# Layer-norm statistics for the last FFN: 56 of the 64 tiles finished inside layer-1 attention, the last 8 left to the routing phase

A Trainium2 kernel in raw Bass, reviewed for correctness before it was run.

## The reference

~~~python
import numpy as np
import jax
import jax.numpy as jnp
def _softmax(x, axis=-1):
    return jax.nn.softmax(x, axis=axis)
def _gelu(x):
    return jax.nn.gelu(x, approximate=True)
def _silu(x):
    return jax.nn.silu(x)
def _sigmoid(x):
    return jax.nn.sigmoid(x)
def _layernorm(x, axis=-1, eps=1e-05):
    m = jnp.mean(x, axis=axis, keepdims=True)
    v = jnp.var(x, axis=axis, keepdims=True)
    return (x - m) / jnp.sqrt(v + eps)
def _scatter_add(tgt, idx, src, axis=0):
    return tgt.at[idx].add(src)
def _segment_sum(src, seg, n):
    return jax.ops.segment_sum(src, seg, n)
kernel_name = 'mk_xattn_ffn_d2_seqx_r8_bf7884'
def setup_inputs(seed: int=0):
    np.random.seed(seed)
    _w = jnp.asarray
    def _rec_inputs():
        import jax
        import jax.numpy as jnp
        _rk = jax.random.key(seed)
        x = 7.22e-05 + 1 * jax.random.normal(jax.random.fold_in(_rk, 1), (128, 64, 128), jnp.float32)
        _lenS = 64 - jax.random.randint(jax.random.fold_in(_rk, 7), (128,), 0, max(1, 64 // 4) + 1, jnp.int32)
        _lenS2 = 64 - jax.random.randint(jax.random.fold_in(_rk, 8), (128,), 0, max(1, 64 // 4) + 1, jnp.int32)
        _ctx_1024P = jax.random.normal(jax.random.fold_in(_rk, 11), (128, 16, 128), jnp.float32)
        _ctx_1024c = jax.random.dirichlet(jax.random.fold_in(_rk, 511), 0.3 * jnp.ones((16,), jnp.float32), (128, 64))
        _ctx_1024t = jnp.einsum('bsk,bkd->bsd', _ctx_1024c, _ctx_1024P)
        _ctx_1024t = _ctx_1024t * jax.lax.rsqrt(jnp.mean(jnp.square(_ctx_1024t)) + 1e-12) * 0.953939
        ctx_1024 = 4.13588e-05 + 0.999923 * (_ctx_1024t + 0.3 * jax.random.normal(jax.random.fold_in(_rk, 611), (128, 64, 128), jnp.float32))
        _validS = jnp.arange(64)[None, :] < _lenS[:, None]
        _validS2 = jnp.arange(64)[None, :] < _lenS2[:, None]
        _causal = jnp.tril(jnp.ones((64, 64), dtype=bool))
        mask_BxS2_ik0 = jnp.where(jnp.broadcast_to(_validS2[:, :], (128, 64)), 0, 1).astype(jnp.int32)
        mask_BxSxS2_bf1 = jnp.ones((128, 64, 64), dtype=bool)
        return (x, ctx_1024, mask_BxS2_ik0, mask_BxSxS2_bf1)
    x, ctx_1024, mask_BxS2_ik0, mask_BxSxS2_bf1 = _rec_inputs()
    def _L0_xattn_setup():
        import jax, jax.numpy as jnp
        import numpy as np
        import math
        B, S, HID, H = (4, 256, 128, 16)
        D = HID // H
        key = jax.random.key(seed)
        ks = jax.random.split(key, 13)
        xavier = lambda k: jax.random.normal(k, (HID, HID), jnp.float32) * math.sqrt(2.0 / (HID + HID))
        return {'q': jax.random.normal(ks[0], (B, S, HID), jnp.float32), 'k': jax.random.normal(ks[1], (B, S, HID), jnp.float32), 'v': jax.random.normal(ks[2], (B, S, HID), jnp.float32), 'padding_mask': jax.random.randint(ks[3], (B, S), 0, 2, jnp.int32), 'Wq': xavier(ks[4]), 'bq': jnp.zeros((HID,), jnp.float32), 'Wk': xavier(ks[5]), 'bk': jnp.zeros((HID,), jnp.float32), 'Wv': xavier(ks[6]), 'bv': jnp.zeros((HID,), jnp.float32), 'Wo': xavier(ks[7]), 'bo': jnp.zeros((HID,), jnp.float32), 'is_causal': 1}
    _L0_xattn_all = _L0_xattn_setup()
    _L0_xattn_in = {k: v for k, v in _L0_xattn_all.items() if k in ('Wq', 'bq', 'Wk', 'bk', 'Wv', 'bv', 'Wo', 'bo')}
    del _L0_xattn_all
    def _L0_ffn_setup():
        import jax, jax.numpy as jnp
        import numpy as np
        B, S, D, E, H = (2, 128, 128, 16, 256)
        TOP_K = 2
        TEMP = 1.0
        key = jax.random.key(seed)
        ks = jax.random.split(key, 4)
        sc_d = 1.0 / np.sqrt(D)
        sc_h = 1.0 / np.sqrt(H)
        return {'x': jax.random.normal(ks[0], (B, S, D), dtype=jnp.float32), 'Wr': jax.random.normal(ks[1], (D, E), dtype=jnp.float32) * sc_d, 'br': jnp.zeros((E,), dtype=jnp.float32), 'W1': jax.random.normal(ks[2], (E, D, H), dtype=jnp.float32) * sc_d, 'b1': jnp.zeros((E, H), dtype=jnp.float32), 'W2': jax.random.normal(ks[3], (E, H, D), dtype=jnp.float32) * sc_h, 'b2': jnp.zeros((E, D), dtype=jnp.float32)}
    _L0_ffn_all = _L0_ffn_setup()
    _L0_ffn_in = {k: v for k, v in _L0_ffn_all.items() if k in ('Wr', 'br', 'W1', 'b1', 'W2', 'b2')}
    del _L0_ffn_all
    def _L1_xattn_setup():
        import jax, jax.numpy as jnp
        import numpy as np
        DIM = 128
        HEAD_DIM = 64
        NUM_HEADS = DIM // HEAD_DIM
        SCALE = HEAD_DIM ** (-0.5)
        key = jax.random.key(seed)
        k_x, k_ctx, k_wq, k_wkv, k_wo = jax.random.split(key, 5)
        B, N, M = (2, 256, 256)
        x = jax.random.normal(k_x, (B, N, DIM), dtype=jnp.float32)
        context = jax.random.normal(k_ctx, (B, M, DIM), dtype=jnp.float32)
        mask = jnp.ones((B, N, M), dtype=bool)
        s = DIM ** (-0.5)
        Wq = jax.random.normal(k_wq, (DIM, DIM), dtype=jnp.float32) * s
        Wkv = jax.random.normal(k_wkv, (DIM, 2 * DIM), dtype=jnp.float32) * s
        Wo = jax.random.normal(k_wo, (DIM, DIM), dtype=jnp.float32) * s
        return {'x': x, 'context': context, 'mask': mask, 'Wq': Wq, 'Wkv': Wkv, 'Wo': Wo}
    _L1_xattn_all = _L1_xattn_setup()
    _L1_xattn_in = {k: v for k, v in _L1_xattn_all.items() if k in ('Wq', 'Wkv', 'Wo')}
    del _L1_xattn_all
    def _L1_ffn_setup():
        import jax, jax.numpy as jnp
        import numpy as np
        B, T, C, H, E = (1, 32, 128, 256, 8)
        STD = 0.02
        key = jax.random.key(seed)
        ks = jax.random.split(key, 8)
        f32 = jnp.float32
        return {'x': jax.random.normal(ks[0], (B, T, C), f32), 'up': jax.random.normal(ks[1], (E, H, C), f32) * STD, 'gate': jax.random.normal(ks[2], (E, H, C), f32) * STD, 'down': jax.random.normal(ks[3], (E, C, H), f32) * STD, 'router': jax.random.normal(ks[4], (E, C), f32) * STD, 'w_up_s': jax.random.normal(ks[5], (H, C), f32) * STD, 'w_gate_s': jax.random.normal(ks[6], (H, C), f32) * STD, 'w_down_s': jax.random.normal(ks[7], (C, H), f32) * STD}
    _L1_ffn_all = _L1_ffn_setup()
    _L1_ffn_in = {k: v for k, v in _L1_ffn_all.items() if k in ('up', 'gate', 'down', 'router', 'w_up_s', 'w_gate_s', 'w_down_s')}
    del _L1_ffn_all
    return {'x': x, 'ctx_1024': ctx_1024, 'mask_BxS2_ik0': mask_BxS2_ik0, 'mask_BxSxS2_bf1': mask_BxSxS2_bf1, 'L0_xattn_Wq': _L0_xattn_in['Wq'], 'L0_xattn_bq': _L0_xattn_in['bq'], 'L0_xattn_Wk': _L0_xattn_in['Wk'], 'L0_xattn_bk': _L0_xattn_in['bk'], 'L0_xattn_Wv': _L0_xattn_in['Wv'], 'L0_xattn_bv': _L0_xattn_in['bv'], 'L0_xattn_Wo': _L0_xattn_in['Wo'], 'L0_xattn_bo': _L0_xattn_in['bo'], 'L0_ffn_Wr': _L0_ffn_in['Wr'], 'L0_ffn_br': _L0_ffn_in['br'], 'L0_ffn_W1': _L0_ffn_in['W1'], 'L0_ffn_b1': _L0_ffn_in['b1'], 'L0_ffn_W2': _L0_ffn_in['W2'], 'L0_ffn_b2': _L0_ffn_in['b2'], 'L1_xattn_Wq': _L1_xattn_in['Wq'], 'L1_xattn_Wkv': _L1_xattn_in['Wkv'], 'L1_xattn_Wo': _L1_xattn_in['Wo'], 'L1_ffn_up': _L1_ffn_in['up'], 'L1_ffn_gate': _L1_ffn_in['gate'], 'L1_ffn_down': _L1_ffn_in['down'], 'L1_ffn_router': _L1_ffn_in['router'], 'L1_ffn_w_up_s': _L1_ffn_in['w_up_s'], 'L1_ffn_w_gate_s': _L1_ffn_in['w_gate_s'], 'L1_ffn_w_down_s': _L1_ffn_in['w_down_s']}
def reference(x, ctx_1024, mask_BxS2_ik0, mask_BxSxS2_bf1, L0_xattn_Wq, L0_xattn_bq, L0_xattn_Wk, L0_xattn_bk, L0_xattn_Wv, L0_xattn_bv, L0_xattn_Wo, L0_xattn_bo, L0_ffn_Wr, L0_ffn_br, L0_ffn_W1, L0_ffn_b1, L0_ffn_W2, L0_ffn_b2, L1_xattn_Wq, L1_xattn_Wkv, L1_xattn_Wo, L1_ffn_up, L1_ffn_gate, L1_ffn_down, L1_ffn_router, L1_ffn_w_up_s, L1_ffn_w_gate_s, L1_ffn_w_down_s):
    import jax
    import jax.numpy as jnp
    def _L0_xattn_ref(q, k, v, padding_mask, Wq, bq, Wk, bk, Wv, bv, Wo, bo, is_causal):
        import jax, jax.numpy as jnp
        import numpy as np
        import math
        B, S, HID, H = (4, 256, 128, 16)
        D = HID // H
        b, s, _ = q.shape
        proj = lambda x, W, bias: (x @ W.T + bias).reshape(b, s, H, D).transpose(0, 2, 1, 3)
        qh, kh, vh = (proj(q, Wq, bq), proj(k, Wk, bk), proj(v, Wv, bv))
        corr = jnp.einsum('bhqd,bhkd->bhqk', qh, kh) / math.sqrt(D)
        corr = jnp.where(padding_mask[:, None, :, None] == 0, jnp.float32(-1000000000.0), corr)
        if is_causal:
            tri = jnp.triu(jnp.ones((s, s), bool), k=1)
            corr = jnp.where(tri[None, None], -jnp.inf, corr)
        prob = jax.nn.softmax(corr, axis=-1)
        hidden = jnp.einsum('bhqk,bhkd->bhqd', prob, vh)
        hidden = hidden.transpose(0, 2, 1, 3).reshape(b, s, H * D)
        return hidden @ Wo.T + bo
    def _L0_ffn_ref(x, Wr, br, W1, b1, W2, b2):
        import jax, jax.numpy as jnp
        import numpy as np
        B, S, D, E, H = (2, 128, 128, 16, 256)
        TOP_K = 2
        TEMP = 1.0
        token_shape = x.shape[:-1]
        d = x.shape[-1]
        xt = x.reshape(-1, d)
        T = xt.shape[0]
        logits = (xt @ Wr + br) / TEMP
        probs = jax.nn.softmax(logits, axis=-1)
        w, idx = jax.lax.top_k(probs, TOP_K)
        w = w / jnp.clip(jnp.sum(w, axis=-1, keepdims=True), 1e-09)
        comb = jnp.zeros((T, E), dtype=xt.dtype)
        comb = comb.at[jnp.arange(T)[:, None], idx].add(w)
        h = jax.nn.gelu(jnp.einsum('td,edh->teh', xt, W1) + b1, approximate=False)
        o = jnp.einsum('teh,eho->teo', h, W2) + b2
        y = jnp.einsum('teo,te->to', o, comb)
        y = xt + y
        return y.reshape(*token_shape, d)
    def _L1_xattn_ref(x, context, mask, Wq, Wkv, Wo):
        import jax, jax.numpy as jnp
        import numpy as np
        DIM = 128
        HEAD_DIM = 64
        NUM_HEADS = DIM // HEAD_DIM
        SCALE = HEAD_DIM ** (-0.5)
        B, N, C = x.shape
        M = context.shape[1]
        H, D = (NUM_HEADS, HEAD_DIM)
        q = (x @ Wq).reshape(B, N, H, D).transpose(0, 2, 1, 3)
        kv = (context @ Wkv).reshape(B, M, 2, H, D).transpose(2, 0, 3, 1, 4)
        k, v = (kv[0], kv[1])
        attn = jnp.einsum('bhnd,bhmd->bhnm', q, k) * SCALE
        attn = jnp.where(mask[:, None, :, :], attn, -jnp.inf)
        attn = jax.nn.softmax(attn, axis=-1)
        out = jnp.einsum('bhnm,bhmd->bhnd', attn, v)
        out = out.transpose(0, 2, 1, 3).reshape(B, N, C)
        return out @ Wo
    def _L1_ffn_ref(x, up, gate, down, router, w_up_s, w_gate_s, w_down_s):
        import jax, jax.numpy as jnp
        import numpy as np
        B, T, C, H, E = (1, 32, 128, 256, 8)
        STD = 0.02
        b, t, c = x.shape
        x_ = x.reshape(b * t, c)
        logits = x_ @ router.T
        idx = jnp.argmax(logits, axis=-1)
        onehot = jax.nn.one_hot(idx, router.shape[0], dtype=x.dtype)
        u = jnp.einsum('bc,ehc->ebh', x_, up)
        g = jnp.einsum('bc,ehc->ebh', x_, gate)
        h = jax.nn.silu(g) * u
        ye = jnp.einsum('ebh,ech->ebc', h, down)
        y = jnp.einsum('ebc,be->bc', ye, onehot)
        ys = jax.nn.silu(x_ @ w_gate_s.T) * (x_ @ w_up_s.T) @ w_down_s.T
        return (y + ys).reshape(b, t, c)
    x = x + _L0_xattn_ref(_layernorm(x, axis=-1), ctx_1024, ctx_1024, mask_BxS2_ik0, L0_xattn_Wq, L0_xattn_bq, L0_xattn_Wk, L0_xattn_bk, L0_xattn_Wv, L0_xattn_bv, L0_xattn_Wo, L0_xattn_bo, 1)
    x = x + _L0_ffn_ref(_layernorm(x, axis=-1), L0_ffn_Wr, L0_ffn_br, L0_ffn_W1, L0_ffn_b1, L0_ffn_W2, L0_ffn_b2)
    x = x + _L1_xattn_ref(_layernorm(x, axis=-1), ctx_1024, mask_BxSxS2_bf1, L1_xattn_Wq, L1_xattn_Wkv, L1_xattn_Wo)
    x = x + _L1_ffn_ref(_layernorm(x, axis=-1), L1_ffn_up, L1_ffn_gate, L1_ffn_down, L1_ffn_router, L1_ffn_w_up_s, L1_ffn_w_gate_s, L1_ffn_w_down_s)
    return x
_drawn_inputs = setup_inputs
def setup_inputs(seed=0):
    import zlib
    import numpy as np
    out = dict(_drawn_inputs(seed))
    spreads = {'L0_xattn_bq': (0.0, 0.597),
     'L0_xattn_bk': (0.0, 0.8),
     'L0_xattn_bv': (0.0, 0.1),
     'L0_xattn_bo': (0.0, 0.1),
     'L0_ffn_br': (0.0, 0.1),
     'L0_ffn_b1': (0.0, 0.368),
     'L0_ffn_b2': (0.0, 0.1)}
    factors = {'L1_ffn_up': 8.0,
     'L1_ffn_gate': 8.0,
     'L1_ffn_down': 8.0,
     'L1_ffn_router': 8.0,
     'L1_ffn_w_up_s': 8.0,
     'L1_ffn_w_gate_s': 8.0,
     'L1_ffn_w_down_s': 8.0}
    for name, (base, spread) in spreads.items():
        noise = np.random.default_rng([zlib.crc32(name.encode()), seed]).standard_normal(out[name].shape)
        drawn = base * np.exp(spread * noise) if base else spread * noise
        out[name] = jnp.asarray(drawn.astype(out[name].dtype))
    for name, factor in factors.items():
        out[name] = (out[name] * factor).astype(out[name].dtype)
    return out
~~~

## The kernel before

This version passed the check below.

Parts that the change does not touch are left out, as marked.

~~~python
from contextlib import ExitStack
import concourse.bass as bass
from concourse import mybir
F32 = mybir.dt.float32
BF16 = mybir.dt.bfloat16
I32 = mybir.dt.int32
U32 = mybir.dt.uint32
U8 = mybir.dt.uint8
ALU = mybir.AluOpType
ACT = mybir.ActivationFunctionType
AX = mybir.AxisListType
P = 128
B, S, C = 128, 64, 128
TILES = B * S // P
GROUPS = TILES // 2
GT = 2 * P
EPS = 1e-5
BIG = -1e30
LEVEL = 2.0 ** -67
H0, D0 = 16, 8
PAIRS = H0 // 2
STRIPS = 4
PER = H0 // STRIPS
H1, D1 = 2, 64
E0, E1, FF = 16, 8, 256
HALVES = FF // P
SLOT = 2 * P
LEAD = 2
FINAL_ROW = 2 * C + 16
X_CHUNKS = 4
# ... lines 31 to 43 left out
def opening(nc, A, R):
    n = TILES // X_CHUNKS
    with ExitStack() as ctx:
        sem = lambda name: R.semaphore(nc, "op_" + name)
# ... lines 48 to 51 left out
        bvs = ctx.enter_context(nc.sbuf_tensor("op_bvs", [P, P], F32))
        warm = ctx.enter_context(nc.sbuf_tensor("op_warm", [P, 1], F32))
        ps_b = ctx.enter_context(nc.psum_tensor("op_ps_b", [P, 512], F32))
        D = Deviations(nc, ctx, R, "n0", 0, n)
# ... lines 56 to 64 left out
        def _(sp):
            for c in range(X_CHUNKS):
                tiles = slice(c * n, (c + 1) * n)
                if c == 1:
                    sp.wait_ge(w_loaded, 16 * len(first))
                sp.dma_start(R.x[:, tiles, :], R.xd[:, tiles, :]).then_inc(R.x_loaded[c], 16)
            for place, data in later:
                sp.dma_start(place, data).then_inc(R.later_loaded, 16)
        @block.scalar
        def _(act):
            for place, data in first:
                act.dma_start(place, data).then_inc(w_loaded, 16)
            act.wait_ge(made, 3)
            act.activation(warm[:, :], R.eps[:, 0:1], ACT.Sqrt)
            D.on_scalar(act)
        @block.gpsimd
        def _(pool):
            def chained(n, instruction):
                instruction.then_inc(made, 1)
                pool.wait_ge(made, n)
            chained(1, pool.memset(R.ident[:, :], 0.0))
            chained(2, pool.affine_select(out=R.ident[:, :], in_=R.ident[:, :], compare_op=ALU.not_equal, fill=1.0,
# ... lines 87 to 113 left out
        def _(dve):
            dve.wait_ge(R.x_loaded[0], 16)
            for t in range(n):
                dve.bn_stats(R.stats[:, t, :], R.x[:, t, :]).then_inc(st_done, 1)
            dve.wait_ge(st_done, n)
            D.first_half(dve)
            dve.wait_ge(w_loaded, 16 * len(first))
            dve.tensor_copy(bvs[:, :], R.bv[:, 0:1].broadcast_to([P, P])).then_inc(spread_ready, 1)
            D.second_half(dve)
            dve.tensor_scalar(R.sharp[:, :], R.pad_i[:, :], 0, D0 ** -0.5, ALU.not_equal, ALU.mult).then_inc(sharp_made, 1)
            dve.wait_ge(made, 2)
            heads = R.ident[:, :].rearrange("p (s j d) -> p j s d", s=STRIPS, d=D0)
            dve.tensor_reduce(R.own[:, :], heads, AX.XY, ALU.add).then_inc(own_ready, 1)
            dve.wait_ge(sharp_made, 1)
            dve.tensor_scalar(R.sharp[:, :], R.sharp[:, :], LEVEL, None, ALU.max).then_inc(sharp_made, 1)
            dve.wait_ge(bias_done, 1)
            dve.tensor_tensor(R.bo[:, :, :], ps_b[:, 0:P].rearrange("p (a c) -> p a c", a=1).broadcast_to([P, 2, C]),
                              R.bo[:, :, :], ALU.add)
            dve.wait_ge(own_ready, 1)
            dve.tensor_scalar(R.own_bk[:, :], R.own[:, :], R.bk[:, 0:1], None, ALU.mult).then_inc(own_ready, 1)
class Deviations:
    def __init__(self, nc, ctx, R, tag, first, last):
        sem = lambda name: R.semaphore(nc, f"{tag}_{name}")
        self.R, self.tiles = R, slice(first, last)
        self.half = ctx.enter_context(nc.sbuf_tensor(tag + "_half", [P, last - first], F32))
        self.link, self.var_done, self.sd_done, self.ready = sem("link"), sem("var_done"), sem("sd_done"), sem("rstd_ready")
    def first_half(self, dve):
        R, half, link, t = self.R, self.half, self.link, self.tiles
        mean = lambda k: R.stats[:, t, 3 * k + 1]
        m2 = lambda k: R.stats[:, t, 3 * k + 2]
        dve.tensor_tensor(R.mean[:, t], mean(0), mean(1), ALU.add).then_inc(link, 1)
        dve.tensor_tensor(half[:, :], mean(0), mean(1), ALU.subtract).then_inc(link, 1)
        dve.tensor_tensor(R.rstd[:, t], m2(0), m2(1), ALU.add).then_inc(link, 1)
        dve.wait_ge(link, 3)
        dve.tensor_scalar(R.mean[:, t], R.mean[:, t], 0.5, None, ALU.mult).then_inc(link, 1)
        dve.tensor_tensor(half[:, :], half[:, :], half[:, :], ALU.mult).then_inc(link, 1)
        dve.tensor_scalar(R.rstd[:, t], R.rstd[:, t], 1.0 / C, None, ALU.mult).then_inc(link, 1)
        dve.wait_ge(link, 6)
        dve.scalar_tensor_tensor(R.rstd[:, t], half[:, :], 0.25, R.rstd[:, t], ALU.mult, ALU.add).then_inc(self.var_done, 1)
    def second_half(self, dve):
        R, t = self.R, self.tiles
        dve.wait_ge(self.sd_done, 1)
        dve.reciprocal(R.rstd[:, t], R.rstd[:, t]).then_inc(self.ready, 1)
        dve.wait_ge(self.ready, 1)
    def on_scalar(self, act):
        t = self.tiles
        act.wait_ge(self.var_done, 1)
        act.activation(self.R.rstd[:, t], self.R.rstd[:, t], ACT.Sqrt, bias=self.R.eps[:, 0:1]).then_inc(self.sd_done, 1)
def layer0_attention(nc, A, R, N):
    NT, NG, E = TILES, GROUPS, N.experts
    CHUNKS = [8] * 6 + [4] * 4
    FIRST = [sum(CHUNKS[:c]) for c in range(len(CHUNKS) + 1)]
    LATE = 3
    CHOOSES = {FIRST[c + 1] // 2 - 1 + LATE: c for c in range(len(CHUNKS))}
    RANKED = [i + 2 if i < NG else i + 1 for i in CHOOSES]
    PLACES = [i + 1 if i < NG else i for i in RANKED]
    LAST = NG + LATE
# ... lines 171 to 176 left out
    with ExitStack() as ctx:
        sb = lambda name, shape, dt=F32: ctx.enter_context(nc.sbuf_tensor("a0_" + name, shape, dt))
        ps = lambda name, shape: ctx.enter_context(nc.psum_tensor("a0_" + name, shape, F32))
        sem = lambda name: R.semaphore(nc, "a0_" + name)
# ... lines 181 to 189 left out
        K = Ranks(nc, ctx, A, R, N, max(CHUNKS))
        DEV = Deviations(nc, ctx, R, "n0b", TILES // X_CHUNKS, TILES)
        (wr, br) = R.router["f0"]
        st, mv = sb("st", [P, 4, 6]), sb("mv", [P, 4, 2])
        var, rstd = sb("var", [P, 4]), sb("rstd", [P, 4])
        xnT2 = sb("xnT2", [P, GT])
        ps_s = ps("ps_s", [P, STRIPS, 512])
# ... lines 197 to 213 left out
        y_done, x_done = sem("y_done"), sem("x_done")
        st_done, ag_done, var_ready, rstd_ready = sem("st_done"), sem("ag_done"), sem("var_ready"), sem("rstd_ready")
        rT_done, rT_ready, l_done, l_ready = (sem(n) for n in ("rT_done", "rT_ready", "l_done", "l_ready"))
        block = ctx.enter_context(nc.Block(no_gpsimd_drain=True))
# ... lines 218 to 232 left out
        def _(pool):
# ... lines 234 to 237 left out
            def inverse(D):
# ... lines 239 to 242 left out
                settle(pool, passed)
                pool.tensor_tensor(rstd[:, :], var[:, :], R.minus_half[:, :], ALU.pow).then_inc(rstd_ready, 1)
            pool.memset(R.vx1[:, :, :, :], 0.0).then_inc(ones_made, 1)
            pool.memset(R.ones[:, :], 1.0).then_inc(ones_made, 1)
# ... lines 247 to 285 left out
        def _(dve):
            def norm(G):
                if needed(G):
                    dve.wait_ge(xk_done, G)
                for u in range(2):
                    dve.tensor_scalar(xn[:, u, :], x_sb[:, 2 * G + u, :], R.mean[:, bass.ds(2 * G + u, 1)], R.rstd[:, bass.ds(2 * G + u, 1)],
                                      ALU.subtract, ALU.mult).then_inc(xn_ready, 1)
            def statistics(g, k):
                dve.wait_ge(x_done, g + 1)
                settle(dve, passed)
                for u in range(2):
                    dve.bn_stats(st[:, 2 * k + u, :], x_sb[:, 2 * g + u, :]).then_inc(st_done, 1)
            def aggregate(D):
                dve.wait_ge(st_done, 4 * D + 4)
                settle(dve, passed)
                for m in range(4):
# ... lines 302 to 323 left out
            def shares(g):
# ... lines 325 to 327 left out
                dve.tensor_tensor(ao[:, :, :, :], o_cols[:, :, :, 0:D0],
                                  rec[:, :, :].rearrange("p u (h a) -> p u h a", a=1).broadcast_to([P, 2, H0, D0]),
                                  ALU.mult).then_inc(ao_ready, 1)
            def keep_logits(r):
                dve.wait_ge(l_done, r + 1)
# ... lines 333 to 457 left out
        def _(pe):
# ... lines 459 to 520 left out
            def body(p, k, low):
# ... lines 522 to 524 left out
                if within(i, NG):
                    scores(i, k)
                if i - 1 in RANKED and not within(i - 1, NG):
                    pe.wait_ge(K.read, RANKED.index(i - 1) + 1)
                if within(i - 1, NG):
# ... lines 530 to 550 left out
                if routed:
# ... lines 552 to 559 left out
                    else:
                        pe.wait_ge(x_done, NG)
                    if i in RANKED and i in PLACES and within(i - 1, NG):
                        pe.wait_ge(K.read, RANKED.index(i) + 1)
                    for v in range(2):
                        last = pe.matmul(l_ps[:, v * E:(v + 1) * E], xnT2[:, v * P:(v + 1) * P], wr[:, :], start=True, stop=True)
                    last.then_inc(l_done, 1)
                if i in RANKED and not within(i - 1, NG):
                    pe.wait_ge(l_ready, min(r + 1, NG))
                    K.rank_matmuls(pe, rank_ps, RANKED.index(i), CHUNKS[RANKED.index(i)])
# ... lines 570 to 581 left out
def layer1_attention(nc, A, R, N):
    NG, NB, K = GROUPS, 4, N.top
    AHEAD = 3
    with ExitStack() as ctx:
        sb = lambda name, shape, dt=F32: ctx.enter_context(nc.sbuf_tensor("a1_" + name, shape, dt))
        ps = lambda name, shape: ctx.enter_context(nc.psum_tensor("a1_" + name, shape, F32))
        sem = lambda name: R.semaphore(nc, "a1_" + name)
# ... lines 589 to 591 left out
        comb, mv = sb("comb", [P, 2, 2, 6]), sb("mv", [P, 2, 2, 2])
        log_var, rstd = sb("log_var", [P, 2, 2]), sb("rstd", [P, 2, 2])
        ctxT = sb("ctxT", [P, NB, GT])
        mask = sb("mask", [P, NB, 2, S], U8)
# ... lines 596 to 604 left out
        scores = ps_s[:, 0:2 * P].rearrange("p (u h k) -> p u h k", u=2, h=H1)
        out_cols = ps_o[:, 0:2 * (P + H1)].rearrange("p (u c) -> p u c", u=2)
        loaded = [sem(f"loaded{g}") for g in range(NB)]
        arrived = [sem(f"arrived{n}") for n in range(2 * NB)]
        share_link, e_ready, taken, comb_st = sem("share_link"), sem("e_ready"), sem("taken"), sem("comb_st")
        var_done, log_ready, rstd_ready = sem("var_done"), sem("log_ready"), sem("rstd_ready")
        hide_ready, passed = sem("hide_ready"), sem("passed")
        xn_ready, xk_done, xnT_ready, kx_ready = sem("xn_ready"), sem("xk_done"), sem("xnT_ready"), sem("kx_ready")
        qv_done, qv_ready, s_done, h_done, mx_done = (sem(n) for n in ("qv_done", "qv_ready", "s_done", "h_done", "mx_done"))
        d_ready, p_ready, t_done, prT_ready, o_done = (sem(n) for n in ("d_ready", "p_ready", "t_done", "prT_ready", "o_done"))
        rec_done, ao_ready, aoT_done, aoT_ready, y_done = (sem(n) for n in ("rec_done", "ao_ready", "aoT_done", "aoT_ready", "y_done"))
        x_done, st_done = sem("x_done"), sem("st_done")
        block = ctx.enter_context(nc.Block(no_gpsimd_drain=True))
        @block.sync
        def _(sp):
            def body(i):
                for g in range(NB):
                    G = NB * i + g
                    if needed(G - NB + 1):
                        sp.wait_ge(hide_ready, G - NB + 1)
                    if needed(G - NB + 1):
                        sp.wait_ge(qv_done, G - NB + 1)
                    sp.dma_start(ctxT[:, g, :], A["ctxT"][:, bass.ds(GT * G, GT)]).then_inc(loaded[g], 16)
                    sp.dma_start(mask[:, g, :, :], A["mask"].rearrange("(t p) k -> p t k", p=P)[:, bass.ds(2 * G, 2), :]).then_inc(loaded[g], 16)
            rounds(sp, body, NG // NB, last=0)
# ... lines 630 to 640 left out
        def _(dve):
            def add_result(k, G, g, use):
                if k > 0:
                    dve.wait_ge(taken, 2 * K * G + 2 * k)
                for u in range(2):
# ... lines 646 to 648 left out
                    dve.scalar_tensor_tensor(R.x[:, t, :], got[:, n, k, :], share[:, k, bass.ds(t, 1)], R.x[:, t, :],
                                             ALU.mult, ALU.add).then_inc(taken, 1)
            def statistics(G, m):
                dve.wait_ge(taken, 2 * K * (G + 1))
# ... lines 653 to 661 left out
            def norm(G, m):
# ... lines 663 to 666 left out
                for u in range(2):
                    dve.tensor_scalar(xn[:, u, :], R.x[:, 2 * G + u, :], mv[:, m, u, 0:1], rstd[:, m, u:u + 1],
                                      ALU.subtract, ALU.mult).then_inc(xn_ready, 1)
            dve.tensor_tensor(share[:, 1, :], N.best[:, :, 1], N.best[:, :, 0], ALU.subtract).then_inc(share_link, 1)
            dve.wait_ge(e_ready, 1)
# ... lines 672 to 674 left out
            dve.wait_ge(share_link, 3)
            dve.tensor_tensor(share[:, 1, :], share[:, 1, :], share[:, 0, :], ALU.mult).then_inc(share_link, 1)
            dve.wait_ge(share_link, 4)
            for G in range(AHEAD):
# ... lines 679 to 685 left out
            def body(i):
                for g in range(NB):
                    G = NB * i + g
                    coming = (G + AHEAD, (g + AHEAD) % NB, i + (g + AHEAD) // NB)
                    if within(G, NG):
# ... lines 691 to 694 left out
                        for u in range(2):
                            hb = hide[:, g % 2, u, :].rearrange("p (a k) -> p a k", a=1).broadcast_to([P, H1, S])
                            last = dve.scalar_tensor_tensor(pr[:, g % 2, u, :, :], hb, 10.0, scores[:, u], ALU.mult, ALU.add)
                        last.then_inc(h_done, 1)
                    if within(G, NG):
# ... lines 700 to 718 left out
                    if within(G - 1, NG):
# ... lines 720 to 724 left out
                        for u in range(2):
                            rb = rec[:, u, :].rearrange("p (h a) -> p h a", a=1).broadcast_to([P, H1, D1])
                            last = dve.tensor_tensor(ao[:, u, :, :], out_cols[:, u, 0:P].rearrange("p (h d) -> p h d", h=H1), rb, ALU.mult)
                        last.then_inc(ao_ready, 1)
                    if within(G + AHEAD, NG):
                        statistics(G + AHEAD, (g + AHEAD) % 2)
                    if within(G - 2, NG):
                        if needed(G - 1):
                            dve.wait_ge(x_done, G - 1)
                        settle(dve, passed)
                        for u in range(2):
                            dve.bn_stats(R.stats[:, 2 * (G - 2) + u, :], R.x[:, 2 * (G - 2) + u, :]).then_inc(st_done, 1)
                    if within(G + AHEAD, NG):
                        aggregate(G + AHEAD, (g + AHEAD) % 2)
            rounds(dve, body, NG // NB)
            body(NG // NB)
        @block.scalar
        def _(act):
            def deviation(G, m):
                act.wait_ge(var_done, G + 1)
                act.activation(log_var[:, m, :], mv[:, m, :, 1], ACT.Ln, bias=R.eps[:, 0:1]).then_inc(log_ready, 1)
                act.wait_ge(log_ready, G + 1)
                act.activation(rstd[:, m, :], log_var[:, m, :], ACT.Exp, scale=-0.5).then_inc(rstd_ready, 1)
            def xk(G, m):
                act.wait_ge(xk_done, G + 1)
                act.activation(xnT[:, :], ps_xk[:, 0:GT], ACT.Copy).then_inc(xnT_ready, 1)
                for h in range(H1):
# ... lines 752 to 785 left out
                        act.activation(aoT[:, :], ps_a[:, 0:GT], ACT.Copy).then_inc(aoT_ready, 1)
                    if within(G - 1, NG):
                        if needed(G):
                            act.wait_ge(t_done, G)
                        act.activation(prT[:, :, :], ps_t[:, 0:GT].rearrange("p (u q) -> p u q", u=2), ACT.Copy).then_inc(prT_ready, 1)
                    if within(G + 1, NG):
                        qv(G + 1, (g + 1) % NB)
                    if within(G, NG):
                        act.wait_ge(d_ready, G + 1)
                        act.activation(pr[:, m, :, :, :], pr[:, m, :, :, :], ACT.Exp, scale=D1 ** -0.5).then_inc(p_ready, 1)
                    if within(G + 2, NG):
                        xk(G + 2, m)
            rounds(act, body, NG // NB)
            body(NG // NB)
        @block.tensor
        def _(pe):
            def proj_xk(G, g, use):
                pe.wait_ge(loaded[g], 32 * (use + 1))
                pe.wait_ge(xn_ready, 2 * G + 2)
                if needed(G):
                    pe.wait_ge(kx_ready, G)
                for u in range(2):
                    pe.transpose(ps_xk[:, u * P:(u + 1) * P], xn[:, u, :], R.ident[:, :])
                pe.matmul(ps_xk[:, GT:2 * GT], w["wk"][:, :], ctxT[:, g, :], start=True, stop=True).then_inc(xk_done, 1)
            def proj_q(G):
# ... lines 811 to 875 left out
def end_phase(nc, R):
# ... lines 877 to 882 left out
    for s in R.semaphores:
        nc.release_semaphore(s)
# ... lines 885 to 890 left out
class Routing:
    REGION = B * S + SLOT
    def __init__(self, nc, ctx, tag, experts, top, width, final=False):
        sb = lambda name, shape, dt=F32: ctx.enter_context(nc.sbuf_tensor(f"{tag}_{name}", shape, dt))
# ... lines 895 to 900 left out
        self.rows_in = nc.dram_tensor(f"{tag}_rows_in", (rows, self.row), F32, kind="Internal").ap()
        if not final:
            self.rows_out = nc.dram_tensor(f"{tag}_rows_out", (self.slots * SLOT, C), F32, kind="Internal").ap()
# ... lines 904 to 913 left out
class Ranks:
    def __init__(self, nc, ctx, A, R, N, most):
        sb = lambda name, shape, dt=F32: ctx.enter_context(nc.sbuf_tensor(f"{N.tag}r_{name}", shape, dt))
        sem = lambda name: R.semaphore(nc, f"{N.tag}r_{name}")
        E, K = N.experts, N.top
# ... lines 919 to 937 left out
    def load_weights(self, sp, shared):
        A, N, tag = self.A, self.N, self.N.tag
        WE = A[tag + "_w"].shape[2]
# ... lines 941 to 951 left out
    def blank_rows(self, queue, engine, blank, first, last):
        N = self.N
# ... lines 954 to 959 left out
    def clear_tails(self, sp, blank, last):
        N = self.N
# ... lines 962 to 968 left out
    def send(self, pool, c, first, last):
        N = self.N
# ... lines 971 to 1001 left out
    def choose(self, dve, first, n):
        step, N, tiles = self.step, self.N, slice(first, first + n)
        step(dve, dve.tensor_copy(self.index_f[:, 0:n, :], self.index[:, 0:n, 0:N.top]))
        step(dve, *[dve.tensor_tensor(N.hit[:, k, tiles, :], self.over_tiles(self.e_f[:, :], n),
                                      self.index_f[:, 0:n, k:k + 1].broadcast_to([P, n, N.experts]), ALU.is_equal) for k in range(N.top)])
        if N.top == 2:
            dve.tensor_tensor(self.chosen[:, 0:n, :], N.hit[:, 0, tiles, :], N.hit[:, 1, tiles, :], ALU.add).then_inc(self.chosen_ready, 1)
        else:
            dve.tensor_copy(self.chosen[:, 0:n, :], N.hit[:, 0, tiles, :]).then_inc(self.chosen_ready, 1)
    def read_ranks(self, dve, rank_ps, c, n):
        dve.wait_ge(self.ranked, c + 1)
# ... lines 1013 to 1015 left out
    def places(self, dve, c, first, n):
        step, N, tiles = self.step, self.N, slice(first, first + n)
        for k in range(N.top):
            step(dve, dve.tensor_tensor(self.prod[:, 0:n, :], N.hit[:, k, tiles, :], self.rank[:, 0:n, :], ALU.mult))
            step(dve, dve.tensor_reduce(N.pos[:, k, tiles], self.prod[:, 0:n, :], AX.X, ALU.add))
            step(dve, dve.tensor_copy(N.pos_i[:, k, tiles], N.pos[:, k, tiles]))
        dve.sem_inc(self.routed, 1)
    def positions(self, dve, rank_ps, c, first, n):
        self.read_ranks(dve, rank_ps, c, n)
        self.places(dve, c, first, n)
    def starts(self, dve):
        E = self.N.experts
# ... lines 1028 to 1040 left out
        step(dve.tensor_tensor(need[:, :], a[:, :], need[:, :], ALU.subtract))
        step(dve.scalar_tensor_tensor(shift[:, :], need[:, :], float(SLOT), start[:, :], ALU.mult, ALU.subtract))
    def slot_experts(self, dve):
        N, E = self.N, self.N.experts
# ... lines 1045 to 1052 left out
    def slot_rows(self, dve):
        N, E = self.N, self.N.experts
        step = lambda *instructions: self.step(dve, *instructions)
        slot_f, slot_x, by_slot = self.slot_f, self.slot_x, self.by_slot
        slots = lambda t: t.rearrange("p (a e) -> p a e", a=1).broadcast_to([P, N.slots, E])
        step(dve.tensor_tensor(by_slot[:, :, :], by_slot[:, :, :], slots(self.shift[:, :]), ALU.mult),
             dve.tensor_scalar(slot_x[:, :], slot_x[:, :], float(E), None, ALU.is_lt),
             dve.tensor_scalar(slot_f[:, :], slot_f[:, :], float(SLOT), -float(N.spare), ALU.mult, ALU.add))
        step(dve.tensor_tensor(slot_f[:, :], slot_f[:, :], slot_x[:, :], ALU.mult))
        step(dve.tensor_reduce(slot_x[:, :], by_slot[:, :, :], AX.X, ALU.add))
        step(dve.scalar_tensor_tensor(N.slot_row[:, :], slot_f[:, :], float(N.spare), slot_x[:, :], ALU.add, ALU.subtract))
    def slots_by_partition(self, dve):
# ... lines 1065 to 1068 left out
        step(dve.tensor_reduce(pair[:, 0:1], found[:, :], AX.X, ALU.add))
        step(dve.scalar_tensor_tensor(found[:, :], self.e_f[:, :], pair[:, 0:1], self.shift[:, :], ALU.is_equal, ALU.mult),
             dve.tensor_scalar(sums[:, 0:1], pair[:, 0:1], float(E), float(SLOT), ALU.is_lt, ALU.mult))
        step(dve.tensor_reduce(sums[:, 1:2], found[:, :], AX.X, ALU.add),
             dve.tensor_scalar(pair[:, 0:1], pair[:, 0:1], float(E - 1), None, ALU.min))
        step(dve.scalar_tensor_tensor(pair[:, 1:2], here, sums[:, 0:1], sums[:, 1:2], ALU.mult, ALU.subtract))
    def keep_slots(self, dve, turned):
        N = self.N
        dve.tensor_copy(N.slot_e[0:1, LEAD:], turned[:, 0:N.slots])
        dve.tensor_copy(N.slot_row[0:1, :], turned[:, P:P + N.slots])
def route_and_share(nc, A, R, N):
    E = N.experts
    STEPS, FOUR, CHUNK, RING = TILES // 4, 4 * P, 16, 9
    CHOSEN_AT = {CHUNK // 4 * (c + 1) - 1: c for c in range(TILES // CHUNK)}
    RANKED_AT = {g + 1: c for g, c in CHOSEN_AT.items()}
    LAST_RANK = max(RANKED_AT)
    with ExitStack() as ctx:
        sb = lambda name, shape, dt=F32: ctx.enter_context(nc.sbuf_tensor(f"f1r_{name}", shape, dt))
        ps = lambda name, shape: ctx.enter_context(nc.psum_tensor(f"f1r_{name}", shape, F32))
        sem = lambda name: R.semaphore(nc, f"f1r_{name}")
        wr, br = R.router["f1"]
        K = Ranks(nc, ctx, A, R, N, CHUNK)
        D = Deviations(nc, ctx, R, "n3", 0, TILES)
        rows = K.xn_all
        away = sb("away", [P, TILES])
        blank, ids = sb("blank", [P, SLOT // P, FINAL_ROW]), sb("ids", [P, TILES], I32)
        xnT = sb("xnT", [P, RING, FOUR])
        hg, hT = sb("hg", [P, 2, HALVES, GT]), sb("hT", [P, 2, HALVES, GT])
        ps_x, ps_l, ps_r, ps_y = (ps(n, [P, 512]) for n in ("ps_x", "ps_l", "ps_r", "ps_y"))
        ps_g, ps_u = [ps(f"ps_g{m}", [P, HALVES, GT]) for m in range(2)], [ps(f"ps_u{m}", [P, HALVES, GT]) for m in range(2)]
        rank_ps = ps_r[:, 0:(CHUNK + 1) * E].rearrange("p (t e) -> p t e", e=E)
        made, blank_ready, ids_ready, away_ready = sem("made"), sem("blank_ready"), sem("ids_ready"), sem("away_ready")
        xn_ready, xT_done, xT_ready = sem("xn_ready"), sem("xT_done"), sem("xT_ready")
        l_done, l_ready = sem("l_done"), sem("l_ready")
        ug_done, g_ready, h_ready, y_done = sem("ug_done"), sem("g_ready"), sem("h_ready"), sem("y_done")
        block = ctx.enter_context(nc.Block(no_gpsimd_drain=True))
        @block.sync
        def _(sp):
            K.load_weights(sp, shared=True)
            sp.wait_ge(blank_ready, 1)
            K.clear_tails(sp, blank[:, :, :], E)
        @block.gpsimd
        def _(pool):
            clear_stale(pool, R)
            pool.iota(ids[:, :], pattern=[[1, TILES]], base=0, channel_multiplier=TILES).then_inc(ids_ready, 1)
            pool.memset(rows[:, :, 2 * C:], 0.0).then_inc(ids_ready, 1)
            pool.memset(blank[:, :, :], 0.0).then_inc(made, 1)
            pool.wait_ge(made, 1)
            pool.memset(blank[:, :, 2 * C:2 * C + 1], float(B * S)).then_inc(blank_ready, 1)
            for t in range(0, TILES, 2):
                K.send(pool, t // CHUNK, t, t + 2)
            pool.wait_ge(K.sent, 16 * TILES * N.top)
        @block.scalar
        def _(act):
            def norm(a):
                if a == 0:
                    act.wait_ge(away_ready, 1)
                for t in range(4 * a, 4 * a + 4):
                    act.activation(rows[:, t, 0:C], R.x[:, t, :], ACT.Identity, scale=R.rstd[:, t:t + 1], bias=away[:, t:t + 1]).then_inc(xn_ready, 1)
            def turned(a):
                act.wait_ge(xT_done, a + 1)
                if needed(2 * (a - RING) + 2):
                    act.wait_ge(ug_done, 2 * (2 * (a - RING) + 2))
                act.activation(xnT[:, a % RING, :], ps_x[:, :], ACT.Copy).then_inc(xT_ready, 1)
            D.on_scalar(act)
            norm(0)
            norm(1)
            turned(0)
            for G in range(GROUPS):
                if G + 1 < STEPS:
                    turned(G + 1)
                act.wait_ge(ug_done, 2 * G + 1)
                if needed(G - 1):
                    act.wait_ge(h_ready, G - 1)
                act.activation(hg[:, G % 2, :, :], ps_g[G % 2][:, :, :], ACT.Silu).then_inc(g_ready, 1)
                if G + 2 < STEPS:
                    norm(G + 2)
        @block.vector
        def _(dve):
            D.first_half(dve)
            D.second_half(dve)
            dve.scalar_tensor_tensor(away[:, :], R.mean[:, :], -1.0, R.rstd[:, :], ALU.mult, ALU.mult).then_inc(away_ready, 1)
            dve.wait_ge(ids_ready, 2)
            dve.tensor_copy(rows[:, :, 2 * C], ids[:, :])
            K.begin(dve)
            for G in range(GROUPS + 1):
                m = G % 2
                if G < STEPS:
                    dve.wait_ge(l_done, G + 1)
                    at = 4 * G % CHUNK
                    dve.tensor_tensor(K.logits[:, at:at + 4, :], ps_l[:, 0:4 * E].rearrange("p (u e) -> p u e", u=4),
                                      br[:, :].rearrange("p (a e) -> p a e", a=1).broadcast_to([P, 4, E]), ALU.add).then_inc(l_ready, 1)
                if G < GROUPS:
                    dve.wait_ge(g_ready, G + 1)
                    dve.wait_ge(ug_done, 2 * G + 2)
                    if needed(G - 1):
                        dve.wait_ge(y_done, G - 1)
                    dve.tensor_tensor(hT[:, m, :, :], ps_u[m][:, :, :], hg[:, m, :, :], ALU.mult).then_inc(h_ready, 1)
                if G > 0:
                    t = slice(2 * G - 2, 2 * G)
# ... lines 1169 to 1184 left out
        def _(pe):
# ... lines 1186 to 1219 left out
            pe.wait_ge(K.ws_loaded, 2 * 16)
            for G in range(GROUPS + 1):
                if G < STEPS:
                    router(G)
                if G + 1 < STEPS:
                    turn(G + 1)
                if G < GROUPS:
                    gate_and_up(G)
                if G in RANKED_AT:
# ... lines 1229 to 1231 left out
def experts(nc, A, R, N, gated, out=None):
    tag, NS = N.tag, N.slots
    W = N.w.shape[2]
    T = SLOT // P
    H = 2 * FF if gated else FF
    B1 = H + HALVES * C
    B2 = B1 + HALVES
    with ExitStack() as ctx:
        sb = lambda name, shape, dt=F32: ctx.enter_context(nc.sbuf_tensor(f"{tag}e_{name}", shape, dt))
        ps = lambda name, shape: ctx.enter_context(nc.psum_tensor(f"{tag}e_{name}", shape, F32))
        sem = lambda name: R.semaphore(nc, f"{tag}e_{name}")
        NB = 8 if N.final else 4
# ... lines 1244 to 1255 left out
        STORES = T if N.final else 1
# ... lines 1257 to 1266 left out
        def _(sp):
            def body(i):
                rows = table(N.slot_row[0:1, bass.ds(NB * i, NB)], NB, mybir.EngineType.SP, N.last_row)
                for n in range(NB):
                    J = NB * i + n
# ... lines 1272 to 1276 left out
        def _(pool):
            clear_stale(pool, R)
            def body(i, summed):
                for n in range(NB):
                    J = NB * i + n
# ... lines 1282 to 1294 left out
            else:
                SUMS = TILES // NB
# ... lines 1297 to 1299 left out
                with pool.Fori(SUMS, NS // NB) as i:
                    body(i, False)
                pool.wait_ge(x2_done, GROUPS)
            for n in range(NB):
                pool.wait_ge(stored[n], 16 * STORES * (NS // NB))
        @block.vector
        def _(dve):
# ... lines 1307 to 1312 left out
            def body(i):
# ... lines 1314 to 1316 left out
                for n in range(NB):
                    J, m = NB * i + n, n % 2
                    if gated and within(J, NS):
                        dve.wait_ge(g_ready, J + 1)
                        if needed(J - 1):
                            dve.wait_ge(y_done, J - 1)
                        dve.tensor_tensor(hT[:, m, :, :], ps_h[m][:, 0:HALVES, :], hg[:, :, :], ALU.mult).then_inc(h_ready, 1)
                    if within(J - 1, NS):
                        l = (n - 1) % NB
# ... lines 1326 to 1341 left out
            if not N.final:
                shifts = N.shift[:, :].rearrange("p (a e) -> p a e", a=1).broadcast_to([P, TILES, N.experts])
                for k in range(N.top):
                    dve.tensor_tensor(prod[:, :, :], N.hit[:, k, :, :], shifts, ALU.mult).then_inc(place_link, 1)
                    dve.wait_ge(place_link, 3 * k + 1)
                    dve.tensor_reduce(moved[:, :], prod[:, :, :], AX.X, ALU.add).then_inc(place_link, 1)
# ... lines 1348 to 1407 left out
                            for j in range(HALVES):
                                last = pe.matmul(ps_y[1 - m][:, u * P:(u + 1) * P], hT[:, 1 - m, j, u * P:(u + 1) * P],
                                                 w[:, l, H + j * C:H + (j + 1) * C], start=(j == 0), stop=(j == HALVES - 1))
                        last.then_inc(y_done, 1)
            rounds(pe, body, NS // NB)
            body(NS // NB)
class Resident:
    def __init__(self, nc, ctx, A):
        sb = lambda name, shape, dt=F32: ctx.enter_context(nc.sbuf_tensor(name, shape, dt))
        self.semaphores, self.stale = [], []
        self.x = sb("x_sb", [P, TILES, C])
        self.stats = sb("stats", [P, TILES, 6])
        self.mean, self.rstd = sb("mean", [P, TILES]), sb("rstd", [P, TILES])
        self.ident = sb("ident", [P, P])
        self.index_i = sb("index_i", [P, 1], I32)
        self.eps, self.hidden = sb("eps", [P, 1]), sb("hidden", [P, 1])
        self.pick, self.causal = sb("pick", [P, 2, S], BF16), sb("causal", [P, 2, S], BF16)
        self.zeros = sb("zeros", [P, SLOT // P, C])
        self.earlier, self.ones = sb("earlier", [P, P], BF16), sb("ones", [P, P], BF16)
        self.count = sb("count", [P, TILES * P * 2 // SLOT + E0], I32)
        self.w0 = {n: sb("w0" + n, [P, P]) for n in ("wq", "wk", "wv", "wo")}
        self.w1 = {n: sb("w1" + n, [P, P]) for n in ("wq", "wk", "wv", "wo")}
        self.bq, self.bk, self.bv = sb("bq", [P, 1]), sb("bk", [P, 1]), sb("bv", [P, 1])
        self.bo = sb("bo", [P, 2, C])
        self.pad_i, self.sharp = sb("pad_i", [P, TILES], I32), sb("sharp", [P, TILES])
# ... lines 1433 to 1439 left out
    def semaphore(self, nc, name):
        self.semaphores.append(nc.alloc_semaphore(name=name))
# ... lines 1442 to 1471 left out
def program(nc, A, out):
    with ExitStack() as ctx:
        R = Resident(nc, ctx, A)
        opening(nc, A, R)
        with ExitStack() as layer:
            N = Routing(nc, layer, "f0", E0, 2, FF + HALVES * C + HALVES + C)
            with ExitStack() as rows:
                N.xn_all = rows.enter_context(nc.sbuf_tensor("f0_xn_all", [P, TILES, C], F32))
                layer0_attention(nc, A, R, N)
                end_phase(nc, R)
                experts(nc, A, R, N, gated=False)
            end_phase(nc, R)
            layer1_attention(nc, A, R, N)
        end_phase(nc, R)
        with ExitStack() as layer:
            N = Routing(nc, layer, "f1", E1, 1, 2 * FF + HALVES * C, final=True)
            route_and_share(nc, A, R, N)
            experts(nc, A, R, N, gated=True, out=out)
        end_phase(nc, R)
        with nc.Block(no_gpsimd_drain=True) as block:
            @block.gpsimd
            def _(pool):
                clear_stale(pool, R)
def kernel(**inputs):
    import concourse.bacc as bacc
# ... lines 1497 to 1499 left out
    A = {n[3:]: nc.dram_tensor(n, a.shape, mybir.dt.from_np(a.dtype), kind="ExternalInput").ap() for n, a in arrays.items()}
    out = nc.dram_tensor("out", (P, TILES, C), F32, kind="ExternalOutput").ap()
# ... lines 1502 to 1505 left out
~~~

## The change

In the kernel before, the last layer norm gets a mean, a reciprocal deviation and a shift for every tile before the routing phase can normalise its first row. The change finishes these for tiles 0 to 55 during the closing steps of layer-1 attention, where their statistics already exist, and keeps the shift in a resident `R.away`. The routing phase then computes only the last eight tiles. ScalarE can start normalising at once and waits only when it reaches those tiles.

~~~diff
--- before.py
+++ after.py
@@ -136,8 +136,9 @@
         sem = lambda name: R.semaphore(nc, f"{tag}_{name}")
         self.R, self.tiles = R, slice(first, last)
         self.half = ctx.enter_context(nc.sbuf_tensor(tag + "_half", [P, last - first], F32))
         self.link, self.var_done, self.sd_done, self.ready = sem("link"), sem("var_done"), sem("sd_done"), sem("rstd_ready")
+        self.away_ready = sem("away_ready")
     def first_half(self, dve):
         R, half, link, t = self.R, self.half, self.link, self.tiles
         mean = lambda k: R.stats[:, t, 3 * k + 1]
         m2 = lambda k: R.stats[:, t, 3 * k + 2]
@@ -154,8 +155,11 @@
         R, t = self.R, self.tiles
         dve.wait_ge(self.sd_done, 1)
         dve.reciprocal(R.rstd[:, t], R.rstd[:, t]).then_inc(self.ready, 1)
         dve.wait_ge(self.ready, 1)
+    def away(self, dve):
+        R, t = self.R, self.tiles
+        dve.scalar_tensor_tensor(R.away[:, t], R.mean[:, t], -1.0, R.rstd[:, t], ALU.mult, ALU.mult).then_inc(self.away_ready, 1)
     def on_scalar(self, act):
         t = self.tiles
         act.wait_ge(self.var_done, 1)
         act.activation(self.R.rstd[:, t], self.R.rstd[:, t], ACT.Sqrt, bias=self.R.eps[:, 0:1]).then_inc(self.sd_done, 1)
@@ -613,8 +617,9 @@
         qv_done, qv_ready, s_done, h_done, mx_done = (sem(n) for n in ("qv_done", "qv_ready", "s_done", "h_done", "mx_done"))
         d_ready, p_ready, t_done, prT_ready, o_done = (sem(n) for n in ("d_ready", "p_ready", "t_done", "prT_ready", "o_done"))
         rec_done, ao_ready, aoT_done, aoT_ready, y_done = (sem(n) for n in ("rec_done", "ao_ready", "aoT_done", "aoT_ready", "y_done"))
         x_done, st_done = sem("x_done"), sem("st_done")
+        D, SHARED_FROM = R.earlier_deviations, GROUPS - 2
         block = ctx.enter_context(nc.Block(no_gpsimd_drain=True))
         @block.sync
         def _(sp):
             def body(i):
@@ -735,8 +740,14 @@
                         for u in range(2):
                             dve.bn_stats(R.stats[:, 2 * (G - 2) + u, :], R.x[:, 2 * (G - 2) + u, :]).then_inc(st_done, 1)
                     if within(G + AHEAD, NG):
                         aggregate(G + AHEAD, (g + AHEAD) % 2)
+                    if isinstance(G, int) and G == SHARED_FROM - 1:
+                        dve.wait_ge(st_done, 2 * (SHARED_FROM - 2))
+                        D.first_half(dve)
+                    if isinstance(G, int) and G == SHARED_FROM + 1:
+                        D.second_half(dve)
+                        D.away(dve)
             rounds(dve, body, NG // NB)
             body(NG // NB)
         @block.scalar
         def _(act):
@@ -794,8 +805,10 @@
                         act.wait_ge(d_ready, G + 1)
                         act.activation(pr[:, m, :, :, :], pr[:, m, :, :, :], ACT.Exp, scale=D1 ** -0.5).then_inc(p_ready, 1)
                     if within(G + 2, NG):
                         xk(G + 2, m)
+                    if isinstance(G, int) and G == SHARED_FROM:
+                        D.on_scalar(act)
             rounds(act, body, NG // NB)
             body(NG // NB)
         @block.tensor
         def _(pe):
@@ -1087,18 +1100,18 @@
         ps = lambda name, shape: ctx.enter_context(nc.psum_tensor(f"f1r_{name}", shape, F32))
         sem = lambda name: R.semaphore(nc, f"f1r_{name}")
         wr, br = R.router["f1"]
         K = Ranks(nc, ctx, A, R, N, CHUNK)
-        D = Deviations(nc, ctx, R, "n3", 0, TILES)
+        D = Deviations(nc, ctx, R, "n3", TILES - 8, TILES)
         rows = K.xn_all
-        away = sb("away", [P, TILES])
+        away = R.away
         blank, ids = sb("blank", [P, SLOT // P, FINAL_ROW]), sb("ids", [P, TILES], I32)
         xnT = sb("xnT", [P, RING, FOUR])
         hg, hT = sb("hg", [P, 2, HALVES, GT]), sb("hT", [P, 2, HALVES, GT])
         ps_x, ps_l, ps_r, ps_y = (ps(n, [P, 512]) for n in ("ps_x", "ps_l", "ps_r", "ps_y"))
         ps_g, ps_u = [ps(f"ps_g{m}", [P, HALVES, GT]) for m in range(2)], [ps(f"ps_u{m}", [P, HALVES, GT]) for m in range(2)]
         rank_ps = ps_r[:, 0:(CHUNK + 1) * E].rearrange("p (t e) -> p t e", e=E)
-        made, blank_ready, ids_ready, away_ready = sem("made"), sem("blank_ready"), sem("ids_ready"), sem("away_ready")
+        made, blank_ready, ids_ready = sem("made"), sem("blank_ready"), sem("ids_ready")
         xn_ready, xT_done, xT_ready = sem("xn_ready"), sem("xT_done"), sem("xT_ready")
         l_done, l_ready = sem("l_done"), sem("l_ready")
         ug_done, g_ready, h_ready, y_done = sem("ug_done"), sem("g_ready"), sem("h_ready"), sem("y_done")
         block = ctx.enter_context(nc.Block(no_gpsimd_drain=True))
@@ -1120,21 +1133,21 @@
             pool.wait_ge(K.sent, 16 * TILES * N.top)
         @block.scalar
         def _(act):
             def norm(a):
-                if a == 0:
-                    act.wait_ge(away_ready, 1)
+                if 4 * (a + 1) > TILES - 8:
+                    act.wait_ge(D.away_ready, 1)
                 for t in range(4 * a, 4 * a + 4):
                     act.activation(rows[:, t, 0:C], R.x[:, t, :], ACT.Identity, scale=R.rstd[:, t:t + 1], bias=away[:, t:t + 1]).then_inc(xn_ready, 1)
             def turned(a):
                 act.wait_ge(xT_done, a + 1)
                 if needed(2 * (a - RING) + 2):
                     act.wait_ge(ug_done, 2 * (2 * (a - RING) + 2))
                 act.activation(xnT[:, a % RING, :], ps_x[:, :], ACT.Copy).then_inc(xT_ready, 1)
-            D.on_scalar(act)
             norm(0)
             norm(1)
             turned(0)
+            D.on_scalar(act)
             for G in range(GROUPS):
                 if G + 1 < STEPS:
                     turned(G + 1)
                 act.wait_ge(ug_done, 2 * G + 1)
@@ -1146,9 +1159,9 @@
         @block.vector
         def _(dve):
             D.first_half(dve)
             D.second_half(dve)
-            dve.scalar_tensor_tensor(away[:, :], R.mean[:, :], -1.0, R.rstd[:, :], ALU.mult, ALU.mult).then_inc(away_ready, 1)
+            D.away(dve)
             dve.wait_ge(ids_ready, 2)
             dve.tensor_copy(rows[:, :, 2 * C], ids[:, :])
             K.begin(dve)
             for G in range(GROUPS + 1):
@@ -1416,9 +1429,9 @@
         sb = lambda name, shape, dt=F32: ctx.enter_context(nc.sbuf_tensor(name, shape, dt))
         self.semaphores, self.stale = [], []
         self.x = sb("x_sb", [P, TILES, C])
         self.stats = sb("stats", [P, TILES, 6])
-        self.mean, self.rstd = sb("mean", [P, TILES]), sb("rstd", [P, TILES])
+        self.mean, self.rstd, self.away = (sb(n, [P, TILES]) for n in ("mean", "rstd", "away"))
         self.ident = sb("ident", [P, P])
         self.index_i = sb("index_i", [P, 1], I32)
         self.eps, self.hidden = sb("eps", [P, 1]), sb("hidden", [P, 1])
         self.pick, self.causal = sb("pick", [P, 2, S], BF16), sb("causal", [P, 2, S], BF16)
@@ -1480,8 +1493,9 @@
                 layer0_attention(nc, A, R, N)
                 end_phase(nc, R)
                 experts(nc, A, R, N, gated=False)
             end_phase(nc, R)
+            R.earlier_deviations = Deviations(nc, layer, R, "n2", 0, TILES - 8)
             layer1_attention(nc, A, R, N)
         end_phase(nc, R)
         with ExitStack() as layer:
             N = Routing(nc, layer, "f1", E1, 1, 2 * FF + HALVES * C, final=True)
~~~

## The check

The check is the build for the chip, then a run in the instruction-level simulator with its race detector on. The run must end, and the outputs must be finite and agree with the reference within bounds. The ways it can end:

A. it passes
B. a data race: two accesses to the same memory (SBUF, PSUM or DRAM) that nothing orders, a PSUM bank conflict among them
C. a semaphore race: a wait that different increments can meet, or an increment or clear that is not ordered with a wait and can change what the wait sees
D. deadlock or hang: instructions wait on each other for ever, whether the build finds the cycle, the simulator stops, or the run times out
E. NaN or inf turns up in an output or on the way
F. wrong values: finite, but they differ from the reference by more than the check allows
G. a read of memory that was never written or still holds another tile's data, or an access out of bounds
H. the build refuses the kernel: no space, an operand or instruction that the hardware rules do not allow, or a check of the builder such as low-precision accumulation
I. the chip stops the program with an error

## The review, before the run

Constants: `TILES` = 64, `GROUPS` = NG = 32, NB = 4, `SHARED_FROM` = 30. The early object covers tiles 0–55 (groups 0–27), and the late one covers 56–63.

**Is the new code emitted?** It needs an int G of 29, 30 and 31, all in round 7. `rounds` is not shown. The DVE body guards `G + AHEAD` with `within`, and ScalarE guards `G + 2`. Neither guard can cut off a register-valued G, so the last round must be peeled. `last=0` on the sync queue, which has no lookahead, agrees. If round 7 were looped, `R.away` would stay unwritten, so this place deserves the least trust.

**Statistics count.** At step G the DVE runs `bn_stats` for group G-2 with two increments. By the end of step 29, groups 0–27 are issued, giving 56 increments. The wait is `2 * (SHARED_FROM - 2)` = 56. All increments come from DVE in program order. The Trainium skill's VectorE page says the pipeline drain does not protect a same-engine read after write, so this wait is required, and it is present. Later `bn_stats` calls write tiles 56 and up, disjoint from the reads.

**Chain inside the early object.**
- Mean and rstd are ordered by `link` at 3 and 6.
- `var_done` releases the Sqrt on ScalarE, and `sd_done` releases the reciprocal.
- `ready` orders rstd before `D.away`; mean was already covered by `link` ≥ 6.
- Each semaphore belongs to one object and is used once.
- Layer-1's own norm uses local `mv` and `rstd`, so nothing else shown in that phase reads `R.mean` or `R.rstd`.

**Deadlock in layer 1.** ScalarE's `on_scalar` ends step 30, after its wait for `d_ready` ≥ 31. DVE reaches that increment only in step 30, after `first_half` at the end of step 29, so `var_done` is already on its way. DVE waits for `sd_done` at the end of step 31. Its earlier work there on group 30 already needs ScalarE's `prT` from step 31, which follows `on_scalar`. No cycle.

**Deadlock in routing.** DVE's `second_half` waits for ScalarE, which first runs `norm(0)`, `norm(1)` and `turned(0)`. `turned(0)` needs PE's first transpose, which needs `xn_ready` from `norm(0)`. That now uses only tiles finished earlier. No logits or ranks from DVE should be needed before the first transpose. The PE prologue is hidden, which leaves a small doubt.

**Tile boundary.** The test is `4 * (a + 1) > TILES - 8`. For a = 13 it is 56 > 56, false, and tiles 52–55 are early ones. For a = 14 it is 60 > 56, so ScalarE waits for the late `away_ready`. DVE has signalled by then.

**Cross-phase ordering.** ScalarE now reads `R.x`, `R.rstd` and `R.away` at phase start without a semaphore. The Block exit orders these. Existing code relies on the same thing: `experts` reads `N.slot_row` on SP at phase start after DVE wrote it. Late `first_half` reads `R.stats` the same way as before.

**Early writes to `rows`.** ScalarE writes columns 0 to C-1, while at phase start Pool and DVE write columns from 2C. Pool's memset already wrote columns from 2C at phase start, so the region is likely free by then.

**Late object against running norms.** It writes mean, rstd and away columns 56–63 while ScalarE reads columns 0–55. Disjoint.

**Lifetimes and space.** `n2_half` (224 bytes per partition) lives in `layer` after `rows` closes, so stack order holds. `R.away` adds 256 bytes and replaces a local of that size in routing. The early object's semaphores are allocated after `end_phase`, so they belong to layer 1's set and retire with it. The extra `away_ready` in the two opening objects is unused and harmless. Layer 1 gains five semaphores over about forty; exhaustion is unlikely.

**Numerics.** The formulas are unchanged, and x is final for each group before `bn_stats` because of the `x_done` wait. The extra Sqrt costs table switches, to its set and back.

Chances: A 88%, B 3%, C 1%, D 2%, E 0.5%, F 2%, G 1.5%, H 2%, I 0%.

Forecast: A

## The result

The version passed the check. It also gave the right result on a Trainium2 chip.

## Which parts matter

Each of these was run through the same check:

- the change without its part at lines 1100 to 1125 (from `made, blank_ready, ids_ready, away_ready = sem("made"), sem("blank_rea`) of the kernel before: deadlocked ("DeadlockException: Deadlock detected! / simulate(): machine quiescent with 33 timeline(s) still parked — deadlock: /   core 0 I-10980: parked on SemWait { wait: SyncWait { sync_type: semaphore, id: 244, ant_name: Some("f1r_tail_ready"), wait_mode: sem_ge_imm, wait_value: Some(1), wait_reg: None }, receive_overhead_ns: 0 }")

## Why

The routing phase may normalise tiles 0 to 55 without waiting for their statistics only if these are complete before it begins, and the phase can finish only if nothing ScalarE waits for there depends on something ScalarE issues later.

**The early half is really emitted.** The first new step sits behind `isinstance(G, int) and G == SHARED_FROM - 1`, the others behind the same test with `SHARED_FROM` and `SHARED_FROM + 1`, and `SHARED_FROM` equals 30. They need steps 29, 30 and 31 to have Python-integer indices, and `rounds` is left out above. `norm(0)` reads `away[:, t:t + 1]` from `R.away`, whose only writer shown is `Deviations.away`. Had the early calls been skipped, those columns would never have been written, and the simulator fills unwritten memory with NaN. The pass with finite outputs therefore indicates that the steps were emitted.

**The statistics are complete.** At step G the DVE issues two `bn_stats` for group G-2. At the end of step 29, groups 0 to 27 have been issued, which is 56 increments. `dve.wait_ge(st_done, 2 * (SHARED_FROM - 2))` waits for exactly 56. The Trainium skill's page "VectorE: DVE Perf Modes" says the DVE's drain does not make a same-engine read after write safe, so this wait carries weight. A smaller count would have left the last statistics unordered with their readers (not run).

**Layer 1 has no cycle.** On DVE, `D.first_half(dve)` ends step 29 and `D.second_half(dve)` comes in step 31. On ScalarE, `D.on_scalar(act)` ends step 30. ScalarE waits for `var_done`, which DVE raised a step earlier. DVE then waits for `sd_done`, which ScalarE raises after its step-30 work. Moving `second_half` ahead of DVE work that ScalarE needs in step 30 would close a cycle (not run).

**The routing phase changes as a set.** ScalarE now runs `norm(0)`, `norm(1)`, `turned(0)` and then `D.on_scalar(act)`. DVE runs `D.first_half(dve)`, then `D.second_half(dve)` with its wait on `sd_done`, and then `D.away(dve)`. ScalarE must therefore not wait for a late tile's shift before `on_scalar`. The new test `if 4 * (a + 1) > TILES - 8:` gives 56 > 56, false, for a = 13, and 60 > 56, true, for a = 14. Only the groups holding tiles 56 to 63 wait.

The run with a part left out bears on this point. Without the part at lines 1100 to 1125, `norm(0)` still waits on the local `away_ready`, which comes before `on_scalar` in ScalarE's order. Nothing increments that semaphore any more, because `D.away` raises the object's own `away_ready`. ScalarE never reaches `on_scalar`, so DVE stays in `second_half` waiting for `sd_done`. The run deadlocked with 33 timelines parked. The one line printed names `f1r_tail_ready`, a semaphore whose code is left out above. That waiter is most likely a consequence, since the part removed does not touch it.

Renaming the semaphore alone would not have been enough. With `if a == 0:` kept and the wait put on `D.away_ready`, ScalarE would wait in `norm(0)` for a signal that DVE sends only after ScalarE's later `on_scalar` (not run).

**The two halves do not overlap.** The late object writes columns 56 to 63 of mean, rstd and away. Before the guarded wait, `norm` on ScalarE reads columns 0 to 55; `on_scalar` touches rstd columns 56 to 63 after waiting for `var_done`.

**Not settled.** No run isolates the 56 count, the tile boundary or the placement of the layer-1 steps. ScalarE's unguarded reads at the start of routing rest on the Block exit. The race detector's silence is the evidence for them.

## On a chip

A simulator pass alone leaves open whether the same-engine waits cover what the silicon needs. Here the version also gave the right result on a Trainium2 chip, which is evidence that they do but not proof for every run.

## The review in hindsight

The forecast was right. The deciding step was the routing trace: "`turned(0)` needs PE's first transpose, which needs `xn_ready` from `norm(0)`. That now uses only tiles finished earlier." Since the boundary test is also false for a = 0 and a = 1, this argues that ScalarE reaches `on_scalar` without needing anything from DVE's late half, apart from the doubt the review noted over the hidden PE prologue.

The review distrusted `rounds` most and argued from the `within` guards that the last round is peeled; the pass agrees.

The review checked the new wait and did not say what the old one would have done, which its forecast did not need. Leaving `if a == 0:` with the local `away_ready` in place is the slip the extra run tested, and it deadlocked. Also, "DVE has signalled by then" was asserted without a trace, but the code bears it out: before `norm(14)` ScalarE passes `act.wait_ge(h_ready, G - 1)` with G = 12, and DVE issues those `h_ready` steps after `D.away(dve)`.

## What to carry to other kernels

When a producer's signal moves to another semaphore object, find every wait on the old semaphore: if nothing else increments it, a single one left behind parks its engine for ever, as the run without lines 1100 to 1125 shows. When a step that another engine waits for moves later in an engine's stream, check that nothing now ahead of it waits, directly or through other engines, on its result. The parked semaphore a deadlock report prints may lie far from the change, so look for the wait whose increment has gone.
